# A change to a kernel

A Trainium2 kernel in raw Bass. Each change is traced through the code before it is run; then its result is given, and at the end why.

## The inputs

From the reference program:

~~~python
kernel_name = 'mk_gnn_ffn_d2_gnn_r16_ad7b88'
~~~

The reference program's inputs, by name, type and shape:

~~~text
x: float32 [6250, 256]
src: int32 [100000]
dst: int32 [100000]
edge_weight: float32 [100000]
L0_gnn_W: float32 [256, 256]
L0_gnn_bias: float32 [256]
L0_gnn_gamma: float32 [256]
L0_gnn_beta: float32 [256]
L0_ffn_attention_mask: float32 [8, 1, 1, 256]
L0_ffn_wr: float32 [256, 1]
L0_ffn_br: float32 [1]
L0_ffn_w1: float32 [256, 1024]
L0_ffn_b1: float32 [1024]
L0_ffn_w2: float32 [1024, 256]
L0_ffn_b2: float32 [256]
L1_gnn_W1: float32 [256, 256]
L1_gnn_b1: float32 [256]
L1_gnn_W2: float32 [256, 256]
L1_gnn_b2: float32 [256]
L1_gnn_eps: float32 [1]
L1_gnn_offset: float32 [256]
L1_gnn_scale: float32 [256]
L1_ffn_Wr: float32 [256, 8]
L1_ffn_br: float32 [8]
L1_ffn_ln_g: float32 [8, 256]
L1_ffn_ln_b: float32 [8, 256]
L1_ffn_W1: float32 [8, 256, 1024]
L1_ffn_b1: float32 [8, 1024]
L1_ffn_W2: float32 [8, 1024, 256]
L1_ffn_b2: float32 [8, 256]
~~~

## The kernel

This version passes the check below. Parts that the changes do not touch are left out, as marked.

~~~python
from contextlib import ExitStack, contextmanager
import concourse.bass as bass
from concourse import mybir
ALU = mybir.AluOpType
ACT = mybir.ActivationFunctionType
AX = mybir.AxisListType
F32 = mybir.dt.float32
I32 = mybir.dt.int32
U32 = mybir.dt.uint32
F32R = mybir.dt.float32r
BF16 = mybir.dt.bfloat16
P = 128
# ... lines 13 to 23 left out
BLK = 6 * GC
# ... lines 25 to 30 left out
CHUNKS = -(-(E + NT * (RUN - 1)) // P)
SLOTS = CHUNKS + NT - 1
# ... lines 33 to 36 left out
STEPS = SLOTS // GB
RING = 56
SLOT_COLUMNS = -(-SLOTS // P)
BANK = 512
# ... lines 41 to 43 left out
NE = 8
# ... lines 45 to 52 left out
assert EP * EJ == E and NG * GC == EJ and RUNS_D * RUN * P < BIG and CHUNKS % GSEM == 0 and SLOTS % GB == 0 and RING % GSEM == 0 and NT % GROUP == 0 and GROUPS % 2 == 1
# ... lines 54 to 59 left out
        self.engine, self.sem, self.base, self.n = engine, sem, 0, 0
# ... lines 61 to 74 left out
        engine.wait_ge(sem, value)
def build(nc, x, src, dst, edge_weight, g0_w, g0_bias, g0_gamma, g0_beta, f0_wr_in, f0_br, f0_w1, f0_b1_in, f0_w2, f0_b2_in,
          g1_w1, g1_b1, g1_w2, g1_b2, g1_eps, g1_offset, g1_scale, m_wr, m_br, m_g, m_b, m_w1, m_b1, m_w2, m_b2, out):
    dram = lambda name, shape, dt=F32: nc.dram_tensor(name, shape, dt, kind="Internal").ap()
# ... lines 79 to 87 stand in the diff
    by_node = lambda a: a[0:(NT - 1) * P, :].rearrange("(t p) d -> p t d", p=P)
    ctx = ExitStack()
    with ctx:
        def sem(name):
            return ctx.enter_context(nc.semaphore(name))
        def sb(name, shape, dt=F32, at=None):
            return (at or ctx).enter_context(nc.sbuf_tensor(name, shape, dt))
        s = Steps(nc.vector, sem("vector_step"))
        dma_open = sem("indirect_dma_open")
        psum = ctx.enter_context(nc.psum_tensor("psum", [P, 8, BANK], F32))
        X = sb("X", [P, NT + 1, D])
        ident = sb("ident", [P, P])
        columns = sb("columns", [P, P])
        before = sb("before", [P, P])
        ones = sb("ones", [P, P])
        last_nodes = sb("last_nodes", [P, 1])
        part = sb("part", [P, 1])
        slot_tile, slot_ring = sb("slot_tile", [1, SLOTS], I32), sb("slot_ring", [1, SLOTS], I32)
        step_rank, tile_of_rank = sb("step_rank", [1, STEPS], I32), sb("tile_of_rank", [1, TP], I32)
# ... lines 107 to 112 left out
        expert = sb("expert", [1, P], I32)
        tile_pairs = sb("tile_pairs", [P, 1], I32)
# ... lines 115 to 117 left out
        def split_product(pe, to, a_hi, a_lo, b_hi, b_lo, first, last):
            pe.matmul(to, a_hi, b_hi, start=first, stop=False)
            pe.matmul(to, a_hi, b_lo, start=False, stop=False)
            return pe.matmul(to, a_lo, b_hi, start=False, stop=last)
# ... lines 122 to 150 left out
        def row_moments(dve, steps):
            moments_of(dve, steps, slice(0, NT))
# ... lines 153 to 160 left out
        def normalise_tile(dve, to, rows, t):
            return dve.tensor_scalar(to, row(rows, t), moments[:, bass.ds(t, 1), 0], rstd[:, bass.ds(t, 1)],
                                     ALU.subtract, ALU.mult)
        graph = ctx.enter_context(ExitStack())
        with ExitStack() as scope, nc.Block() as block:
            here = lambda name, shape, dt=F32: sb(name, shape, dt, scope)
# ... lines 167 to 173 stand in the diff
            field_ints = at_early("field_ints", [P, 2, 4 * P], I32, 6 * SLOTS + 14 * P)
            ends_i = here("ends_i", [P, 2, EJ], I32)
            src_i, dst_i = ends_i[:, 0, :], ends_i[:, 1, :]
            fields = here("fields", [P, 2, EJ])
# ... lines 178 to 180 left out
            tile_i = code.bitcast(I32)
# ... lines 182 to 190 left out
            padded_i = here("padded_i", [P, NT], I32)
# ... lines 192 to 196 left out
            tile_size, size_of_rank, end_of_rank, first_of_rank = (here(w, [P, TP]) for w in ("tile_size", "size_of_rank", "end_of_rank", "first_of_rank"))
            own_order, rank = here("own_order", [P, 1]), here("rank", [P, 1])
            tile_first = here("tile_first", [P, 1])
            end_i, last_slot = here("end_i", [P, NT], I32), here("last_slot", [P, NT])
            rank_tile_f, rank_tile_i = here("rank_tile_f", [P, TP]), here("rank_tile_i", [P, TP], I32)
            rise = here("rise", [P, 3, NT])
            slot_values = here("slot_values", [P, 3, SLOT_COLUMNS])
            slot_columns = here("slot_columns", [P, 6, SLOT_COLUMNS])
            slot_rank, slot_tile_f, ring_no, slot_lo, slot_hi, slot_row = (slot_columns[:, f, :] for f in range(6))
            chunk_of_slot = here("chunk_of_slot", [P, SLOT_COLUMNS])
# ... lines 207 to 209 left out
            slot_no = here("slot_no", [P, SLOT_COLUMNS])
# ... lines 211 to 213 left out
            passed = over[:, 0:SLOT_COLUMNS * NT].rearrange("p (k t) -> p k t", t=NT)
            passed_of = over[:, SLOT_COLUMNS * NT:2 * SLOT_COLUMNS * NT].rearrange("p (k t) -> p k t", t=NT)
            ring_start = here("ring_start", [P, CHUNKS // RING])
            moved = here("moved", [P, EG, RUNS_D])
            place = here("place", [P, NG, RUNS_D], I32)
            slot_i, high_i = here("slot_i", [P, 2, GC], I32), here("high_i", [P, 2, GC], I32)
            at_i, at_b = here("at_i", [P, 2, 2, GC], I32), here("at_b", [P, 2, 2, GC], BF16)
            row_i, column_i = at_i[:, 0, :, :], at_i[:, 1, :, :]
# ... lines 222 to 228 stand in the diff
            rec = here("rec", [P, RECS, RUNS_D, RUN, 2])
            xn = here("xn", [P, 4, D])
            tile_size_wide, tile_wide = xn[:, 0, 0:P], xn[:, 0, P:2 * P]
            size_order, rank_hot, smaller, first_wide = (xn[:, 1, 64 * i:64 * i + NT] for i in range(4))
            minus_mean = here("minus_mean", [P, NT])
            small_i = value[:].rearrange("p u k f c j -> p (u k f c j)").bitcast(I32)[:, 0:2 * P + NBLK * NG]
# ... lines 235 to 243 left out
            consts_done, hot_done = sem("consts_done"), sem("hot_done")
            counts_made, counts_kept = sem("counts_made"), sem("counts_kept")
            COLUMN_TOTALS, SAME_GROUP, GROUP_TOTALS, SUMS_OVER_GROUPS, RANKED_TILES, FIRSTS, BASES = 1, 2, 3, 5, 7, 8, 9
# ... lines 247 to 253 stand in the diff
            ranked, slots_read = sem("ranked"), sem("slots_read")
            to_row_ready = sem("to_row_ready")
            permuted, rec_kept = sem("permuted"), sem("rec_kept")
# ... lines 257 to 262 left out
                return min(BLK, EJ - b * BLK)
            def base_bank(b):
                return psum[0:TP, 4 + b // 4, b % 4 * BLK:b % 4 * BLK + columns_of(b)]
            def chunk_groups(k):
# ... lines 267 to 272 stand in the diff
            @block.sync
            def _(sp):
                sp.dma_start(src_i[0:EP, :], src.rearrange("(p j) -> p j", j=EJ)).then_inc(src_in, 16)
                sp.dma_start(dst_i[0:EP, :], dst.rearrange("(p j) -> p j", j=EJ)).then_inc(rest_in, 16)
# ... lines 277 to 286 left out
                for t in range(NT):
                    sp.wait_ge(xn_ready, t + 1)
                    sp.dma_start(table[0][t * P:(t + 1) * P, :], xn[:, t % 4, :]).then_inc(stored[t % 4], 16)
                sp.wait_ge(map_kept, 1)
# ... lines 291 to 298 stand in the diff
                    sp.dma_start(to[:], of.rearrange("(a k) -> a k", a=1)).then_inc(map_in, 16)
                for u in range(2):
                    sp.wait_ge(scattered[u], 16 * RUNS_D * (NG // 2))
                for u in range(4):
                    sp.wait_ge(stored[u], 16 * (NT // 4 + (u < NT % 4)))
                sp.wait_ge(map_in, 64)
            @block.gpsimd
            def _(pool):
# ... lines 307 to 309 left out
                pool.iota(small_i[:, P + 8:P + 8 + SLOT_COLUMNS], [[P, SLOT_COLUMNS]], base=0, channel_multiplier=1).then_inc(iota_done, 1)
# ... lines 311 to 328 left out
            def _(dve):
# ... lines 330 to 335 left out
                s(dve.tensor_copy(slot_no[:], small_i[:, P + 8:P + 8 + SLOT_COLUMNS]))
                s(dve.tensor_copy(run_no[:], small_i[:, P + 16:P + 16 + RUNS_D]))
                s(dve.tensor_scalar(ident[:], columns[:], part[:, 0:1], None, ALU.is_equal))
                s(dve.tensor_scalar(before[:], columns[:], part[:, 0:1], None, ALU.is_gt))
                s(dve.memset(ones[:], 1.0))
                s(dve.tensor_scalar(last_nodes[:], part[:], float(NLAST), None, ALU.is_lt))
                group_v = group_of[:].rearrange("p b g -> p (b g)")
                s(dve.tensor_copy(group_v, small_i[:, 2 * P:2 * P + NBLK * NG]))
                s(dve.tensor_scalar(over[:, 0:NBLK * NG], group_v, float(1 - GC), None, ALU.is_ge))
                s(dve.scalar_tensor_tensor(group_v, group_v, 0.0, over[:, 0:NBLK * NG],
                                           ALU.is_le, ALU.mult))
                s(dve.tensor_copy(in_group[0:NG, :], tile_i[0:NG, :]))
                s(dve.tensor_scalar(over[0:NG, :], in_group[0:NG, :], float(1 - GC), None, ALU.is_ge))
                s(dve.scalar_tensor_tensor(in_group[0:NG, :], in_group[0:NG, :], 0.0,
                                           over[0:NG, :], ALU.is_le, ALU.mult))
                dve.engine_nop().then_inc(consts_done, 1)
                s(dve.scalar_tensor_tensor(ranker_f[:], ident[:], float(BIG), before[:], ALU.mult, ALU.add))
                s(dve.tensor_scalar(off_edges[:], part[:], float(EP), None, ALU.is_ge))
# ... lines 354 to 357 left out
                s(dve.memset(shift[:], float(TRASH)))
                s(dve.memset(rank_tile_f[:], float(NT)))
# ... lines 360 to 363 left out
                for t in range(NT):
                    dve.tensor_scalar(hot[0:EP, t, :], tile_b[0:EP, :], float(t), None, ALU.is_equal).then_inc(hot_done, 1)
# ... lines 366 to 373 left out
                s(dve.scalar_tensor_tensor(code[0:EP, :], dst_i[0:EP, :], float(P), src_i[0:EP, :], ALU.mult, ALU.add))
# ... lines 375 to 384 left out
                s(dve.tensor_scalar(padded_i[0:NG, :], total[0:NG, 0:NT], float(RUN - 1), None, ALU.add))
# ... lines 386 to 389 left out
                dve.tensor_scalar(run_slot[0:NG, 0:NT], first_run[0:NG, :], float(RUN), None, ALU.mult).then_inc(counts_kept, 1)
                dve.wait_ge(counts_kept, RUNS_KNOWN)
                dve.wait_ge(counts_made, SUMS_OVER_GROUPS)
                s(dve.tensor_scalar(tile_size_wide[0:NT, :], psum[0:NT, 3, 64:64 + P], float(RUN - 1), None, ALU.add))
# ... lines 394 to 397 left out
                dve.tensor_scalar(rank_hot[0:NT, :], columns[0:NT, 0:NT], rank[0:NT, 0:1], None, ALU.is_equal).then_inc(tiles_ordered, 1)
# ... lines 399 to 406 left out
                dve.tensor_scalar(first_wide[0:NT, :], ident[0:NT, 0:NT], tile_first[0:NT, 0:1], None, ALU.mult).then_inc(tiles_ordered, 1)
# ... lines 408 to 414 left out
                for bank, n in ((4, 4 * BLK), (5, EJ - 4 * BLK)):
                    at = slice((bank - 4) * 4 * BLK, (bank - 4) * 4 * BLK + n)
                    dve.tensor_tensor(base_lo[0:TP, at], psum[0:TP, bank, 0:n], base_hi[0:TP, at], ALU.subtract).then_inc(lo_kept, 1)
# ... lines 418 to 421 left out
                def spread_edges(k):
                    n = chunk_groups(k)
                    dve.tensor_tensor(spread[0:NG, 0:n, :], edges[0:NG, :].unsqueeze(1).to_broadcast([NG, n, 2 * (NT + 1)]),
                                      ident[0:NG, EG * k:EG * k + n].unsqueeze(2).to_broadcast([NG, n, 2 * (NT + 1)]),
                                      ALU.mult).then_inc(spread_ready, 1)
                def place_runs(k):
# ... lines 428 to 432 left out
                    s(dve.tensor_tensor(reached, of[:, :, 0:NT + 1].unsqueeze(2).to_broadcast(four),
                                        run_no[:].unsqueeze(1).unsqueeze(3).to_broadcast(four), ALU.is_le))
                    s(dve.tensor_tensor(reached, reached, of[:, :, NT + 1:2 * (NT + 1)].unsqueeze(2).to_broadcast(four), ALU.mult))
                    s(dve.tensor_reduce(moved[:, 0:n, :], reached, AX.X, ALU.add))
                    dve.scalar_tensor_tensor(place[:, EG * k:EG * k + n, :], run_no[:].unsqueeze(1).to_broadcast([P, n, RUNS_D]), float(RUN),
# ... lines 438 to 441 left out
                def order_slots():
# ... lines 443 to 450 left out
                    wide = [P, SLOT_COLUMNS, NT]
                    s(dve.tensor_tensor(passed, slot_no[:].unsqueeze(2).to_broadcast(wide), last_slot[:].unsqueeze(1).to_broadcast(wide), ALU.is_gt))
                    s(dve.tensor_reduce(slot_rank, passed, AX.X, ALU.add))
                    for f in range(3):
                        s(dve.tensor_tensor(passed_of, passed, rise[:, f, :].unsqueeze(1).to_broadcast(wide), ALU.mult))
                        s(dve.tensor_reduce(slot_values[:, f, :], passed_of, AX.X, ALU.add))
                    s(dve.tensor_tensor(chunk_of_slot[:], slot_no[:], slot_rank, ALU.subtract))
                    s(dve.tensor_scalar(chunk_of_slot[:], chunk_of_slot[:], float(CHUNKS - 1), None, ALU.min))
                    s(dve.tensor_scalar(slot_row, slot_rank, -1.0, part[:, 0:1], ALU.mult, ALU.add))
                    s(dve.scalar_tensor_tensor(slot_lo, chunk_of_slot[:], -float(P), slot_values[:, 0, :], ALU.mult, ALU.add))
# ... lines 461 to 463 left out
                    past_ring = passed_of[:, :, 0:rings]
                    s(dve.tensor_scalar(ring_start[:], columns[:, 1:1 + rings], float(RING), None, ALU.mult))
                    s(dve.tensor_tensor(past_ring, chunk_of_slot[:].unsqueeze(2).to_broadcast([P, SLOT_COLUMNS, rings]),
                                        ring_start[:].unsqueeze(1).to_broadcast([P, SLOT_COLUMNS, rings]), ALU.is_ge))
# ... lines 468 to 478 stand in the diff
                    dve.tensor_reduce(slot_i[0:EP, u, :], psum[0:EP, 2 * u:2 * u + 2, 0:GC * TB].rearrange("p b (j t) -> p j b t", t=TB),
                                      AX.XY, ALU.max).then_inc(slots_read, 1)
                def keep_records(g):
# ... lines 482 to 486 left out
                for g in range(NG):
                    u = g % 2
                    if u == 0:
# ... lines 490 to 496 left out
                        for v in range(2):
                            ins = dve.tensor_tensor(to_column[0:EP, v], column_b[0:EP, v, :].unsqueeze(1).to_broadcast([EP, SLOT_C, GC]),
                                                    column_table[0:EP], ALU.is_equal)
# ... lines 500 to 503 left out
                    for k in range(PARTS):
                        dve.tensor_tensor(value[0:EP, u, k], to_column[0:EP, u].unsqueeze(1).to_broadcast(shape),
                                          parts[k][0:EP, :, g * GC:(g + 1) * GC].unsqueeze(2).to_broadcast(shape), ALU.mult)
                    for q in range(ROW_PIECES):
                        of = slice(q * GC // ROW_PIECES, (q + 1) * GC // ROW_PIECES)
                        dve.tensor_tensor(to_row[0:EP, u, :, of], row_b[0:EP, u, of].unsqueeze(1).to_broadcast([EP, P, GC // ROW_PIECES]),
                                          row_table[0:EP], ALU.is_equal).then_inc(to_row_ready, 1)
# ... lines 511 to 526 left out
            def _(act):
                act.wait_ge(consts_done, 1)
                act.copy(row_table[:], columns[:].unsqueeze(2).to_broadcast([P, P, GC // ROW_PIECES])).then_inc(parts_made, 1)
                act.copy(column_table[:], columns[:, 0:SLOT_C].unsqueeze(2).to_broadcast([P, SLOT_C, GC])).then_inc(parts_made, 1)
                act.wait_ge(fields_left, 1)
                act.copy(part_hi[0:EP], fields[0:EP]).then_inc(parts_made, 1)
                act.wait_ge(fields_left, 2)
                act.copy(part_mid[0:EP], fields[0:EP]).then_inc(parts_made, 1)
                act.wait_ge(counts_made, BASES)
                act.copy(base_hi[0:TP, 0:4 * BLK], psum[0:TP, 4, 0:4 * BLK]).then_inc(hi_kept, 1)
                act.copy(base_hi[0:TP, 4 * BLK:EJ], psum[0:TP, 5, 0:EJ - 4 * BLK]).then_inc(hi_kept, 1)
                for g in range(NG):
# ... lines 539 to 542 left out
                        act.wait_ge(scale_ready, 1)
                    for t in tiles_in(g):
                        if t >= 4:
                            act.wait_ge(stored[t % 4], 16 * (t // 4))
# ... lines 547 to 553 stand in the diff
                    pe.wait_ge(hot_done, t + 1)
                    for b in range(NBLK):
                        ins = pe.matmul(psum[0:columns_of(b), 0, b * 64 + t:b * 64 + t + 1], hot[0:EP, t, b * BLK:b * BLK + columns_of(b)],
                                        ones_b[0:EP, :], start=True, stop=True)
# ... lines 558 to 598 left out
                for g in range(NG):
# ... lines 600 to 607 left out
                            pe.wait_ge(to_row_ready, ROW_PIECES * g + j * ROW_PIECES // GC + 1)
                        ins = pe.matmul(sums_of(u), to_row[0:EP, u, :, j], value[0:EP, u, :, :, :, j].rearrange("p k f c -> p (k f c)"),
                                        start=j == 0, stop=j == GC - 1)
                    ins.then_inc(permuted, 1)
# ... lines 612 to 618 stand in the diff
        finish_tile = sb("finish_tile", [1, STEPS], I32, at=graph)
        def edge_fields(scope, name):
            return (sb(name + "source", [P, CHUNKS], I32, at=scope), sb(name + "local", [P, SLOTS], at=scope), sb(name + "weight", [P, SLOTS], at=scope))
        HB = HM // P
# ... lines 623 to 625 left out
        later = (later_field("source", CHUNKS, I32, 0), later_field("local", SLOTS, F32, CHUNKS), later_field("weight", SLOTS, F32, CHUNKS + SLOTS))
# ... lines 627 to 629 left out
        node_stats = sb("node_stats", [P, KD, NT + 1, 6], at=norm_scope)
        assert nc.sbuf_base >= later_fields + 4 * (CHUNKS + 2 * SLOTS)
# ... lines 632 to 637 left out
        class EdgeFields:
# ... lines 639 to 653 left out
            def keep(self, sp):
                sp.wait_ge(self.weights_made, 2)
                for of, to in zip((source, local, weight), kept_fields):
                    sp.dma_start(to, of[:]).then_inc(self.fields_out, 16)
                sp.wait_ge(self.fields_out, 48)
            def turn(self, pe):
                for b in range(7):
# ... lines 661 to 663 left out
                    ins = pe.transpose(psum[:, b // 4, b % 4 * P:b % 4 * P + n], rows[0:n, b, 0:2 * P:2], ident[0:n, 0:n])
                    if b in (3, 6):
                        ins.then_inc(self.turned, 1)
                for b in range(7):
                    n, own = self.rows_of(b, SLOTS), self.rows_of(b, CHUNKS)
                    for f in range(2):
                        to = psum[:, 2 + 2 * f + b // 4, b % 4 * P:b % 4 * P + n]
                        ins = pe.matmul(to, rows[0:own, b, f:2 * P:2], chunk_hot[0:own, 0, b * P:b * P + n], start=True, stop=b == 0)
                        if b > 0:
                            ins = pe.matmul(to, rows[:, b - 1, f:2 * P:2], chunk_hot[:, 1, b * P:b * P + n], start=False, stop=True)
                    if b in (3, 6):
                        ins.then_inc(self.slots_turned, 1)
            def make(self, dve):
                code_i, local_i = self.code_i, self.local_i
                for h, (start, end) in enumerate(self.halves(CHUNKS)):
# ... lines 679 to 685 left out
                for h, (start, end) in enumerate(self.halves(SLOTS)):
# ... lines 687 to 693 left out
                    dve.tensor_tensor(weight[:, start:end], psum[:, 4 + h, 0:n], in_slot[:, start:end], ALU.mult).then_inc(self.weights_made, 1)
                dve.wait_ge(self.locals_made, 2)
                dve.wait_ge(self.weights_made, 2)
        class FinishedTile:
# ... lines 698 to 700 left out
            def stage(self, act, k, t):
                wait(act, self.turned, k)
                act.copy(self.rows[:], row(A, t)).then_inc(self.staged, 1)
            def turn(self, pe, k, bank_free, times):
                wait(pe, bank_free, times)
                pe.wait_ge(self.staged, k + 1)
                for i in range(KD):
                    ins = pe.transpose(psum[:, 7, i * P:(i + 1) * P], self.rows[:, i * P:(i + 1) * P], ident[:])
                ins.then_inc(self.turned, 1)
        class NodeRows:
# ... lines 711 to 721 left out
            def keep_turned(self, act, k):
                act.wait_ge(self.tile.turned, k + 1)
                act.copy(self.xt[:].rearrange("p k n -> p (k n)"), psum[:, 7, 0:D]).then_inc(self.xt_out, 1)
# ... lines 725 to 742 left out
            def keep_across(self, act, k, t):
                act.wait_ge(self.counted, k + 1)
                act.sem_inc(dma_open, 1)
                act.copy(row(A, t), psum[:, 7, D:2 * D]).then_inc(self.across_out, 1)
        class GraphTiles:
# ... lines 748 to 773 left out
            def load(self, sp):
# ... lines 775 to 778 left out
                sp.dma_start(self.scale[:], g1_scale.partition_broadcast(P)).then_inc(self.loaded, 16)
                sp.dma_start(self.offset[:], g1_offset.partition_broadcast(P)).then_inc(self.loaded, 16)
                sp.dma_start(self.wr[:], m_wr.rearrange("(k p) n -> p k n", p=P)).then_inc(self.loaded, 16)
                sp.dma_start(router_bias[:], m_br.partition_broadcast(P)).then_inc(self.loaded, 16)
            def turn(self, pe, k):
                self.tile.turn(pe, k, self.made_out, k)
            def keep_turned(self, act, k):
                act.wait_ge(self.tile.turned, k + 1)
                act.copy(self.xt[:].rearrange("p k n -> p (k n)"), psum[:, 7, 0:D]).then_inc(self.xt_out, 1)
# ... lines 788 to 863 left out
            def turn_normal(self, pe, k):
                pe.wait_ge(self.normal_ready, k + 1)
                wait(pe, self.normal_out, k)
                for i in range(KD):
                    ins = pe.transpose(psum[:, self.BANK_OF, i * P:(i + 1) * P], self.normal[:, i * P:(i + 1) * P], ident[:])
                ins.then_inc(self.normal_turned, 1)
            def keep_normal_turned(self, act, k):
                act.wait_ge(self.normal_turned, k + 1)
                wait(act, self.scored, k)
                act.copy(self.normal_t[:], psum[:, self.BANK_OF, 0:D]).then_inc(self.normal_out, 1)
# ... lines 874 to 885 left out
        def order_finishes(dve):
# ... lines 887 to 891 left out
            s(dve.scalar_tensor_tensor(complete[:], finished[:, 0:STEPS], -float(NT), complete[:], ALU.add, ALU.mult))
            s(dve.tensor_scalar(finish_tile[:, 0:STEPS], complete[:], float(NT), None, ALU.add))
        gathered = [sem(f"gathered{u}") for u in range(8)]
        def aggregate(rows, name, through_mlp, source, local, weight):
# ... lines 896 to 898 left out
            with ExitStack() as scope, nc.Block() as block:
# ... lines 900 to 908 left out
                def first_slot_after(q):
                    return next(first for first in range(0, SLOTS, GSEM) if landed_by(first) >= q)
# ... lines 911 to 915 left out
                def tile_to_finish(n, engine):
                    of_tiles = "the order is clamped to the tiles"
# ... lines 918 to 924 left out
                def _(sp):
# ... lines 926 to 928 left out
                    if not through_mlp:
                        edges.keep(sp)
                        for to, of in ((f0_gamma, g0_gamma), (f0_beta, g0_beta), (f0_bias, g0_bias), (f0_b1, f0_b1_in)):
                            sp.dma_start(to[:], of).then_inc(params, 16)
                        for to, of in ((f0_wr, f0_wr_in), (f0_br_row, f0_br), (f0_eps, g1_eps)):
                            sp.dma_start(to[:], of.partition_broadcast(P)).then_inc(params, 16)
                        sp.dma_start(f0_b2[:], f0_b2_in.partition_broadcast(2)).then_inc(params, 16)
# ... lines 936 to 960 left out
                def _(dve):
                    def make_routes(n, g):
                        for j in range(g * GSEM, (g + 1) * GSEM):
                            ins = dve.tensor_scalar(route[:, (n * GB + j) % (GB + GSEM), :], columns[:], local[:, n * GB + j:n * GB + j + 1],
                                                    weight[:, n * GB + j:n * GB + j + 1], ALU.is_equal, ALU.mult)
                        ins.then_inc(routed, 1)
                    def add_sums(n, g):
                        first = n * GB + g * GSEM
                        _, tiles = nc.values_load_multi_w_load_instructions(
                            slot_tile[0:1, first:first + GSEM], engines=(mybir.EngineType.DVE,), min_val=0, max_val=NT - 1,
                            skip_runtime_bounds_check_because="the map is clamped to the tiles")
                        if n + 1 < STEPS:
                            make_routes(n + 1, g)
                        for j in range(GSEM):
                            c = first + j
                            to = row(A, tiles[j])
# ... lines 977 to 979 left out
                            dve.tensor_tensor(to, to, sums_of(c), ALU.add).then_inc(added, 1)
# ... lines 981 to 1021 left out
                def _(pe):
# ... lines 1023 to 1027 left out
                    for n in range(STEPS):
                        u = n % 2
                        for g in range(GROUPS_OF):
# ... lines 1031 to 1035 left out
                            _, at = nc.values_load_multi_w_load_instructions(
                                slot_ring[0:1, first:first + GSEM], engines=(mybir.EngineType.PE,), min_val=0, max_val=RING - 1,
                                skip_runtime_bounds_check_because="the ring's places are below its size")
                            for j in range(g * GSEM, (g + 1) * GSEM):
# ... lines 1040 to 1042 left out
                                ins = pe.matmul(sums_of(c), route[:, c % (GB + GSEM), :], row(got, at[j % GSEM]), start=True, stop=True)
# ... lines 1044 to 1071 left out
                def _(act):
# ... lines 1073 to 1094 left out
                    if through_mlp:
# ... lines 1096 to 1098 left out
                        act.wait_ge(added, SLOTS + 1)
# ... lines 1100 to 1114 left out
                    else:
                        act.wait_ge(added, SLOTS + 1)
# ... lines 1117 to 1125 left out
        with nc.Block() as block:
# ... lines 1127 to 1144 left out
            guess = here("guess", [P, 2 * PER_STEP], I32)
# ... lines 1146 to 1179 left out
            class TopK:
                PRODUCTS = 12
                def __init__(self):
                    of = lambda what, shape, dt=F32: here("topk_" + what, shape, dt)
                    self.valid, self.sign, self.key = of("valid", [P, NT]), of("sign", [P, NT], I32), of("key", [P, NT], I32)
                    self.half_i, self.hi, self.lo = of("half_i", [P, NT], I32), of("hi", [P, NT]), of("lo", [P, NT])
# ... lines 1186 to 1199 left out
                def search(self, dve, s):
                    valid, sign, key, half_i, hi, lo = self.valid, self.sign, self.key, self.half_i, self.hi, self.lo
                    junk, cand, hits, want = self.junk, self.cand, self.hits, self.want
                    above, equal, rank, colsum = self.above, self.equal, self.rank, self.colsum
                    w_i = wgt[:].bitcast(I32)
# ... lines 1205 to 1207 left out
                    s(dve.tensor_copy(hi[:], half_i[:]))
                    s(dve.tensor_scalar(half_i[:], key[:], 0xFFFF, None, ALU.bitwise_and))
                    s(dve.tensor_copy(lo[:], half_i[:]))
                    s(dve.scalar_tensor_tensor(hi[:], hi[:], 1.0, valid[:], ALU.add, ALU.mult))
                    s(dve.tensor_scalar(hi[:], hi[:], -1.0, None, ALU.add))
                    def find(keys, T, at):
                        wide = [P, DIGITS, NT]
                        for d in range(4):
                            unit = float(16 ** (3 - d))
                            s(dve.tensor_scalar(cand[:], columns[:, 1:1 + DIGITS], unit, T[:, 0:1], ALU.mult, ALU.add))
                            s(dve.tensor_tensor(self.reached[:], keys[:].unsqueeze(1).to_broadcast(wide),
                                                cand[:].unsqueeze(2).to_broadcast(wide), ALU.is_ge))
                            dve.tensor_reduce(hits[:], self.reached[:], AX.X, ALU.add).then_inc(counted, 1)
                            dve.wait_ge(counted_all, at + d + 1)
# ... lines 1222 to 1224 left out
                    find(hi, self.T_hi, 0)
                    dve.tensor_scalar(above[:], hi[:], self.T_hi[:, 0:1], 0.0, ALU.is_gt, ALU.add,
# ... lines 1227 to 1229 left out
                    s(dve.tensor_scalar(equal[:], hi[:], self.T_hi[:, 0:1], None, ALU.is_equal))
                    s(dve.scalar_tensor_tensor(lo[:], lo[:], 1.0, equal[:], ALU.add, ALU.mult))
                    s(dve.tensor_scalar(lo[:], lo[:], -1.0, None, ALU.add))
                    find(lo, self.T_lo, 5)
                    s(dve.tensor_scalar(equal[:], lo[:], self.T_lo[:, 0:1], None, ALU.is_equal))
                    dve.tensor_scalar(junk[:], lo[:], self.T_lo[:, 0:1], 0.0, ALU.is_gt, ALU.add,
# ... lines 1236 to 1249 left out
            def _(sp):
                sp.dma_start(w2[:].rearrange("p (k n) -> p k n", k=HB), f0_w2.rearrange("(k p) n -> p k n", p=P)).then_inc(loaded, 16)
                table_rows = table[1].rearrange("(t p) d -> p t d", p=P)
                for m in range(UNITS):
                    if m == UNITS - 3:
                        sp.wait_ge(hid, HB * UNITS)
                        for to, of in zip(later, kept_fields):
                            sp.dma_start(to[:], of).then_inc(loaded, 16)
# ... lines 1258 to 1263 left out
            def _(pe):
                def turn_back(p):
                    pe.wait_ge(active, KD * (1 + -(-p // PER_STEP)))
                    wait(pe, summed, p - 1)
                    for j, t in enumerate(tiles_in(p)):
                        for k in range(KD):
                            ins = pe.transpose(psum[:, BACK[p % 2], j * D + k * P:j * D + (k + 1) * P], A[:, t, k * P:(k + 1) * P], ident[:])
                    ins.then_inc(back, 1)
                def turn(p):
                    pe.wait_ge(normal, tiles_in(p).stop)
                    wait(pe, kept, p)
                    for j in range(len(tiles_in(p))):
                        for k in range(KD):
                            ins = pe.transpose(psum[:, FORTH, j * D + k * P:j * D + (k + 1) * P], normal_of(p)[:, j, k * P:(k + 1) * P], ident[:])
# ... lines 1278 to 1283 left out
                def first_product(n, m):
                    u = m % 2
                    pe.wait_ge(x_ready, m + 1)
                    for b in range(HB):
                        at_b = m * HB + b
                        wait(pe, hid_out, at_b - 2)
                        for k in range(KD):
                            at_w = slice((k * HB + b) * P, (k * HB + b + 1) * P)
# ... lines 1292 to 1306 left out
                def second_product(n, m):
                    u = m % 2
                    pe.wait_ge(h_split, (m + 1) * 4)
                    for j in range(2):
                        wait(pe, made_out, 2 * m + (j - 1))
                        for b in range(HB):
                            at_h = slice(b * MT + j * P, b * MT + (j + 1) * P)
                            at_w = slice(b * D, (b + 1) * D)
# ... lines 1315 to 1336 left out
            def _(act):
# ... lines 1338 to 1345 left out
                def keep_turned(p):
                    act.wait_ge(turned, p + 1)
                    act.copy(pair_of(A, p), psum[:, FORTH, 0:len(tiles_in(p)) * D].rearrange("p (j d) -> p j d", d=D)).then_inc(kept, 1)
                def round_x(m):
                    act.wait_ge(kept, m + 1)
                    wait(act, hid, HB * (m - 1))
                    act.copy(by_tile(xt_hi[:, m % 2, :, :]), unit_of(m)).then_inc(x_hi_ready, 1)
                def hidden(n, m):
                    wait(act, made, 2 * (m - 1))
                    for q in range(4):
# ... lines 1356 to 1361 left out
                        of = slice(q * QUARTER, (q + 1) * QUARTER)
                        act.wait_ge(hid_out, m * HB + (q + 1) * (HB // 4))
                        act.copy(ht_hi[:, m % 2, of], ht[:, of]).then_inc(h_hi, 1)
# ... lines 1365 to 1374 left out
                def keep_made(m):
                    act.wait_ge(x_ready, m + 1)
                    for j in range(2):
                        scale_rows(m, j)
                        act.wait_ge(made, 2 * m + (j + 1))
                        act.copy(A[:, 2 * m + j, :], psum[:, MADE + j, 0:D]).then_inc(made_out, 1)
                        for i in turns_behind(m, j):
                            keep_turned(i)
                act.copy(w1_hi[:], w1[:]).then_inc(high, 1)
# ... lines 1384 to 1393 left out
                act.copy(w2_hi[:], w2[:]).then_inc(high, 1)
                act.copy(b2_hi[:], b2[:]).then_inc(high, 1)
                act.copy(ones_r[:], ones[0:2, :]).then_inc(high, 1)
# ... lines 1397 to 1406 left out
            def _(pool):
# ... lines 1408 to 1412 left out
                for n in range(-1, UNITS):
                    if n + 1 < UNITS:
                        m = n + 1
                        for q in range(4):
                            of = slice(q * QUARTER, (q + 1) * QUARTER)
# ... lines 1418 to 1422 left out
            def _(dve):
# ... lines 1424 to 1439 left out
                s(dve.memset(topk.want[:], float(TOPK)))
                s(dve.memset(topk.T_hi[:], 0.0))
                s(dve.memset(topk.T_lo[:], 0.0))
                def sum_and_moments(p):
# ... lines 1444 to 1448 left out
                    for j, t in enumerate(tiles):
                        ins = dve.bn_stats(stat[:, j, :], X[:, t, :])
                    s(ins)
                    for j, t in enumerate(tiles):
                        ins = dve.bn_aggr(moments[:, t, :], stat[:, j, :])
                    s(ins)
                def inverse_roots(first, end):
                    of = slice(2 * first, min(2 * end, NT))
# ... lines 1457 to 1459 left out
                    s(dve.tensor_scalar(i, v.bitcast(I32), 1, None, ALU.logical_shift_right))
                    s(dve.tensor_scalar(y.bitcast(I32), i, -1.0, float(MAGIC), ALU.mult, ALU.add))
# ... lines 1462 to 1465 left out
                def normalise(p):
                    wait(dve, turned, p - 1)
                    for j, t in enumerate(tiles_in(p)):
                        normalise_tile(dve, normal_of(p)[:, j, :], X, t).then_inc(normal, 1)
                    dve.wait_ge(normal, tiles_in(p).stop)
                    for j, t in enumerate(tiles_in(p)):
# ... lines 1472 to 1501 left out
                def add_made(m):
# ... lines 1503 to 1508 left out
                    for j, t in enumerate(tiles):
                        ins = dve.bn_stats(stat[:, j, :], X[:, t, :])
                    s(ins)
                    for j, t in enumerate(tiles):
                        ins = dve.bn_aggr(moments[:, t, :], stat[:, j, :])
                    s(ins)
                def normalise_made(m):
                    tiles = tiles_in(m)
                    wait(dve, stored, m - 1)
                    for j, t in enumerate(tiles):
# ... lines 1519 to 1531 left out
        sb("later_fields", [P, -(-(later_fields - nc.sbuf_base) // 4) + CHUNKS + 2 * SLOTS], at=field_scope)
# ... lines 1533 to 1536 left out
        node_of = sb("node_of", [P, SC], I32)
        home_of = sb("home_of", [P, SC], I32)
        share_of = sb("share_of", [P, SC])
        with ExitStack() as scope, nc.Block() as block:
# ... lines 1541 to 1550 left out
            nodes, homes = here("nodes", [P, 2, 2], I32), here("homes", [P, 2, 2], I32)
# ... lines 1552 to 1560 left out
            def early(what, shape, dt=F32):
# ... lines 1562 to 1564 left out
                at, routing_at[0] = routing_at[0], routing_at[0] + (size + 31) // 32 * 32
                assert routing_at[0] <= inner_end
                return nc.alloc_sbuf_tensor_at("r_" + what, shape, dt, offset=at)
            C = 2 * NT
# ... lines 1569 to 1574 left out
            count, ntile_i, ntile = early("count", [P, NE]), early("ntile_i", [P, NE], I32), early("ntile", [P, NE])
            tiles_upto, first = early("tiles_upto", [P, NE]), early("first", [P, NE])
            past, exp_f = early("past", [P, NE]), early("exp_f", [P, 1])
            at = early("at", [P, C, NE])
            slot_f, slot, slot_part = early("slot_f", [P, C]), early("slot", [P, C], I32), early("slot_part", [P, C], I32)
# ... lines 1580 to 1604 left out
            def rounds(engine, start, work, loop=None):
                def at(n, u, left):
# ... lines 1607 to 1612 left out
                for n in range(start, 2):
                    work(at(n, n % 2, 4))
# ... lines 1615 to 1625 left out
            def _(sp):
# ... lines 1627 to 1642 left out
                sp.dma_start(b2[:].rearrange("p e n -> p (e n)"), m_b2.rearrange("e n -> (e n)").partition_broadcast(P)).then_inc(params, 16)
# ... lines 1644 to 1654 left out
            def _(pool):
# ... lines 1656 to 1685 left out
                for j in range(2):
                    pool.tensor_scalar(past_end[:, j:j + 1], part[:], float((NT + j) * P + 1), None, ALU.add).then_inc(prepared, 1)
# ... lines 1688 to 1700 left out
            def _(pe):
# ... lines 1702 to 1746 left out
                pe.matmul(psum[0:1, 7, 0:P], exp_f[:], ident[:], start=True, stop=True).then_inc(ranked, 1)
# ... lines 1748 to 1763 left out
            def _(dve):
# ... lines 1765 to 1843 left out
                dve.tensor_scalar(exp_f[:], exp_f[:], float(NE - 1), None, ALU.min).then_inc(chosen, 1)
# ... lines 1845 to 1866 left out
                def map_and_shares():
# ... lines 1868 to 1872 left out
                    dve.tensor_scalar(tile_pairs[:], tile_pairs[:], float(-PEELED), None, ALU.add).then_inc(chosen, 1)
# ... lines 1874 to 1890 left out
            def _(act):
# ... lines 1892 to 1895 left out
                def work(part):
                    if part(1):
# ... lines 1898 to 1900 left out
                        for q in range(4):
# ... lines 1902 to 1908 left out
                            act.copy(ht_hi[:, u, of], ht[:, of]).then_inc(h_hi, 1)
                    if part(2):
# ... lines 1911 to 1913 left out
                        act.copy(w1_hi[:, u, :], w1[:, u, :]).then_inc(w1_hi_ready, 1)
# ... lines 1915 to 1917 left out
                    if part(1):
# ... lines 1919 to 1921 left out
                        act.copy(w2_hi[:, u, :], w2[:, u, :]).then_inc(w2_hi_ready, 1)
# ... lines 1923 to 1925 left out
                for g in range(GROUPS):
# ... lines 1927 to 1931 left out
                    for i in range(GROUP):
                        act.activation(fields[:, u, 1, 2 * i:2 * i + 2, :].rearrange("p c h -> p (c h)"),
                                       is_hi[:, u, 2 * i:2 * i + 2, :].rearrange("p c h -> p (c h)"),
                                       ACT.Copy, scale=float(P * (g * GROUP + i))).then_inc(fields_ready, 1)
# ... lines 1936 to 1969 left out
~~~

## The check

Each version is built for the chip and then run in the instruction-level simulator with its race detector on. The run must end, and the outputs must be finite and agree with the reference within bounds. A version can fail by a data race, a semaphore race, a deadlock, NaN or inf, wrong values, a read of memory that it has not written, or a refusal by the build. The simulator fills memory that was never written with NaN and refuses most reads of bytes that still belong to an earlier tile.

## Change 1, to the kernel above

~~~diff
--- before.py
+++ after.py
@@ -79,9 +79,9 @@
     table = [dram("table0", (NT * P, D)), dram("table1", (NT * P, D))]
     records = dram("records", (2 * RECORDS,))
     kept_fields = [dram("edge_source", (P, CHUNKS), I32), dram("edge_local", (P, SLOTS)), dram("edge_weights", (P, SLOTS))]
-    slot_map = dram("slot_map", (6 * SLOT_COLUMNS, P), I32)
-    slot_rank_row, slot_tile_row, slot_ring_row, slot_lo_row, slot_hi_row, slot_row_row = (
-        slot_map[f * SLOT_COLUMNS:(f + 1) * SLOT_COLUMNS, :].rearrange("k p -> (k p)")[0:SLOTS] for f in range(6))
+    slot_map = dram("slot_map", (3 * SLOT_COLUMNS, P), I32)
+    slot_rank_row, slot_tile_row, slot_ring_row = (
+        slot_map[f * SLOT_COLUMNS:(f + 1) * SLOT_COLUMNS, :].rearrange("k p -> (k p)")[0:SLOTS] for f in range(3))
     tile_of_rank_row = dram("tile_of_rank_row", (TP,), I32)
     expert_table = dram("expert_table", ((NT + 1) * P, D + NE))
     expert_row = dram("expert_row", (P,), I32)
@@ -167,7 +167,6 @@
             ROW_PIECES, PARTS, RECS, STATS_PER, XN_FROM, XN_PER = 2, 3, 4, 7, 9, 2
             early = -(-(nc.sbuf_base + 18 * 4 * D) // 32) * 32
             at_early = lambda name, shape, dt, before: nc.alloc_sbuf_tensor_at(name, shape, dt, offset=early + 4 * before)
-            slot_bounds = at_early("slot_bounds", [P, 3, SLOTS], I32, 0)
             in_slot = at_early("in_slot", [P, SLOTS], F32, 3 * SLOTS)
             chunk_hot = at_early("chunk_hot", [P, 2, SLOTS], F32, 4 * SLOTS)
             rows = at_early("rows", [P, 7, 2 * P], F32, 6 * SLOTS)
@@ -222,7 +221,7 @@
             row_b, column_b = at_b[:, 0, :, :], at_b[:, 1, :, :]
             row_table = here("row_table", [P, P, GC // ROW_PIECES], BF16)
             column_table = here("column_table", [P, SLOT_C, GC], BF16)
-            slot_rows = row_table[0:6 * SLOT_COLUMNS].rearrange("p r j -> p (r j)").bitcast(I32)[:, 0:P]
+            slot_rows = row_table[0:3 * SLOT_COLUMNS].rearrange("p r j -> p (r j)").bitcast(I32)[:, 0:P]
             to_row = here("to_row", [P, 2, P, GC], BF16)
             to_column = here("to_column", [P, 2, SLOT_C, GC], BF16)
             value = here("value", [P, 2, PARTS, 2, SLOT_C, GC], BF16)
@@ -247,7 +246,7 @@
             COLUMNS_KEPT, GROUPS_KEPT, RUNS_KNOWN = 1, 2, 3
             hi_kept, lo_kept, bases_moved = sem("base_hi_kept"), sem("base_lo_kept"), sem("bases_moved")
             map_ready, map_turned, map_kept = sem("map_ready"), sem("map_turned"), sem("map_kept")
-            map_moved, map_in, bounds_in = sem("map_moved"), sem("map_in"), sem("slot_bounds_in")
+            map_moved, map_in, bounds_spread = sem("map_moved"), sem("map_in"), sem("slot_bounds_spread")
             tiles_ordered = sem("tiles_ordered")
             RANKS_KNOWN, FIRSTS_KNOWN = 1, 2
             spread_ready, edges_spread, placed = sem("spread_ready"), sem("edges_spread"), sem("placed")
@@ -267,6 +266,9 @@
                 return min(EG, NG - EG * k)
             def sums_of(u):
                 return psum[:, 5 + u, 0:PARTS * 2 * SLOT_C]
+            def bounds_of(f, h):
+                bank, at = (((0, 0), (1, 0)), ((2, 0), (3, 0)), ((4, 0), (7, P)))[f][h]
+                return psum[:, bank, at:at + min(BANK, SLOTS - h * BANK)]
             def tiles_in(g):
                 first = max(0, g - XN_FROM) * XN_PER
                 return range(first, min(NT, first + XN_PER)) if g >= XN_FROM else range(0)
@@ -291,8 +293,6 @@
                 sp.dma_start(slot_map, slot_rows).then_inc(map_moved, 16)
                 sp.dma_start(tile_of_rank_row.rearrange("(a r) -> a r", a=1), rank_tile_i[0:1, :]).then_inc(map_moved, 16)
                 sp.wait_ge(map_moved, 32)
-                for f, of in enumerate((slot_lo_row, slot_hi_row, slot_row_row)):
-                    sp.dma_start(slot_bounds[:, f, :], of.partition_broadcast(P)).then_inc(bounds_in, 16)
                 of_step = slot_rank_row.rearrange("(n g) -> n g", g=GB)[:, 0:1].rearrange("n a -> a n")
                 sp.dma_start(step_rank[:], of_step, allow_slow_non_contiguous=True).then_inc(map_in, 16)
                 for to, of in ((slot_tile, slot_tile_row), (slot_ring, slot_ring_row), (tile_of_rank, tile_of_rank_row)):
@@ -468,11 +468,14 @@
                     s(dve.tensor_reduce(ring_no, past_ring, AX.X, ALU.add))
                     s(dve.tensor_scalar(slot_tile_f, slot_values[:, 1, :], rank_tile_f[:, 0:1], None, ALU.add))
                     dve.scalar_tensor_tensor(ring_no, ring_no, -float(RING), chunk_of_slot[:], ALU.mult, ALU.add).then_inc(map_ready, 1)
-                    dve.wait_ge(bounds_in, 48)
-                    s(dve.tensor_scalar(in_slot[:], slot_bounds[:, 0, :], part[:, 0:1], None, ALU.is_le))
-                    s(dve.scalar_tensor_tensor(in_slot[:], slot_bounds[:, 1, :], part[:, 0:1], in_slot[:], ALU.is_gt, ALU.mult))
-                    s(dve.tensor_scalar(chunk_hot[:, 0, :], slot_bounds[:, 2, :], part[:, 0:1], None, ALU.is_equal))
-                    s(dve.tensor_scalar(chunk_hot[:, 1, :], slot_bounds[:, 2, :], float(P), part[:, 0:1], ALU.add, ALU.is_equal))
+                    for h in range(2):
+                        of = slice(h * BANK, min(SLOTS, (h + 1) * BANK))
+                        lo, hi, first = (bounds_of(f, h) for f in range(3))
+                        dve.wait_ge(bounds_spread, h + 1)
+                        s(dve.tensor_scalar(in_slot[:, of], lo, part[:, 0:1], None, ALU.is_le))
+                        s(dve.scalar_tensor_tensor(in_slot[:, of], hi, part[:, 0:1], in_slot[:, of], ALU.is_gt, ALU.mult))
+                        s(dve.tensor_scalar(chunk_hot[:, 0, of], first, part[:, 0:1], None, ALU.is_equal))
+                        s(dve.tensor_scalar(chunk_hot[:, 1, of], first, float(P), part[:, 0:1], ALU.add, ALU.is_equal))
                 def read_slots(g):
                     u = g % 2
                     dve.wait_ge(ranked, g + 1)
@@ -547,7 +550,7 @@
                         act.activation(xn[:, t % 4, :], row(X, t), ACT.Identity, bias=minus_mean[:, t:t + 1],
                                        scale=rstd[:, t:t + 1]).then_inc(xn_ready, 1)
                 act.wait_ge(map_turned, 1)
-                act.copy(slot_rows, psum[0:6 * SLOT_COLUMNS, 7, 0:P]).then_inc(map_kept, 1)
+                act.copy(slot_rows, psum[0:3 * SLOT_COLUMNS, 7, 0:P]).then_inc(map_kept, 1)
             @block.tensor
             def _(pe):
                 for t in range(NT):
@@ -612,7 +615,15 @@
                     if g % EG == 0 and g // EG + 1 < NG // EG:
                         edges_of(g // EG + 1)
                 pe.wait_ge(map_ready, 1)
-                pe.transpose(psum[0:6 * SLOT_COLUMNS, 7, 0:P], slot_columns[:].rearrange("p f k -> p (f k)"), ident[:]).then_inc(map_turned, 1)
+                pe.transpose(psum[0:3 * SLOT_COLUMNS, 7, 0:P], slot_columns[:, 0:3, :].rearrange("p f k -> p (f k)"), ident[:]).then_inc(map_turned, 1)
+                for h in range(2):
+                    for f in range(3):
+                        to = bounds_of(f, h)
+                        for k in range(4 * h, min(SLOT_COLUMNS, 4 * h + 4)):
+                            n = min(P, SLOTS - k * P)
+                            ins = pe.matmul(to[:, (k - 4 * h) * P:(k - 4 * h) * P + n], slot_columns[:, 3 + f, k:k + 1].to_broadcast([P, P]),
+                                            ident[:, 0:n], start=True, stop=True)
+                    ins.then_inc(bounds_spread, 1)
         A = sb("A", [P, 2 * UNITS, D], at=graph)
         complete = sb("complete", [1, STEPS], at=graph)
         finished = sb("finished", [1, STEPS + 1], at=graph)
~~~

### Trace

1. Hunks in order.
   - DRAM `slot_map` shrinks from 6 to 3 `SLOT_COLUMNS` blocks, and the names `slot_lo_row`, `slot_hi_row` and `slot_row_row` go.
   - `slot_bounds` goes. `in_slot`, `chunk_hot` and `rows` keep their offsets.
   - `slot_rows`, over `row_table`, shrinks to 3 * SLOT_COLUMNS partitions.
   - Semaphore `bounds_in` becomes `bounds_spread`.
   - `bounds_of(f, h)` is new, over banks 0 to 4 and bank 7 from column P.
   - SP loses three broadcast loads.
   - DVE reads the bounds from PSUM in two halves.
   - ACT copies fewer PSUM rows.
   - PE transposes three fields, then runs broadcast matmuls that increment `bounds_spread`.

2. Sizes. `rows` is `[P, 7, 2 * P]` and `turn` runs `for b in range(7)` over `SLOTS` and `CHUNKS`. The printed assertions do not give SLOTS directly, but seven blocks of 128 put it in 769 to 896, so SLOT_COLUMNS = 7. The old map used 42 rows and the new one uses 21. `slot_rows` takes partitions 0 to 20, the ACT source is `psum[0:21, 7, 0:P]`, and `slot_map` is (21, 128). All three agree.

3. Field order. `slot_rank, slot_tile_f, ring_no, slot_lo, slot_hi, slot_row` are fields 0 to 5. The transpose of `slot_columns[:, 0:3, :]` gives rows f*7+k, which match the three remaining DRAM rows. The matmuls use `3 + f`, so f=0 is lo, f=1 is hi and f=2 is row. DVE unpacks `lo, hi, first` in the same order. This closes.

4. Bounds of `bounds_of`. For h=0 the width is min(512, SLOTS) = 512 at column 0 of banks 0, 2 and 4. For h=1 the width is SLOTS-512, at most 384. Banks 1 and 3 start at 0. Bank 7 starts at 128, so it ends at or below 512. No slice crosses a bank.

5. Matmul loops.
   - h=0: k = 0..3, each n=128, writing columns 0, 128, 256 and 384.
   - h=1: k = 4, 5, 6; the last has n = SLOTS-768, from 1 to 128.
   - Together the writes cover exactly the width that DVE reads, so no unwritten PSUM word is read.

6. Values. The stationary operand has slot_columns[p, 3+f, k] in every column, and the moving operand is `ident[p, n]`. The output [m, n] is the sum over p of value[p] * ident[p, n] = value[n], the same on all partitions m. That is the former partition broadcast of row k*128+n. Could a bad value in an unused slot spread through 0*NaN? `slot_no` comes from an iota over all P partitions and SLOT_COLUMNS, and `chunk_of_slot`, `slot_row` and `slot_lo` are computed with full-width operations. The values are small integers, and each sum has one nonzero product by 1.0. Losing the I32 rounding leaves them unchanged.

7. Accumulation flags. Every matmul has `start=True, stop=True`. Per the Trainium skill on PSUM, a first matmul clears the bank's bits but not its data, so earlier 128-column pieces of a bank survive. In bank 7 the clear leaves the transpose result in 0:P intact as well.

8. Operand legality. Output is fp32 in PSUM, K=128, M=128, N at most 128. The stationary pattern steps one row in dim 0 and 0 in the free dim, both within an ordinary pattern. On DVE, `tensor_scalar` takes one PSUM input, and `scalar_tensor_tensor` takes `hi` from PSUM and `in_slot` from SBUF: one PSUM tensor only. `part` is an SBUF pointer scalar. Outputs are fp32 SBUF.

9. Are banks 0 to 3 free when PE writes them? `read_slots` reads `2 * u:2 * u + 2` on DVE. PE's last group waits on `to_row_ready`, issued on DVE after the data from `slots_read` is consumed, and then on `map_ready`. VectorE is strict FIFO and `map_ready` comes late in `order_slots`. Could DVE issue `order_slots` before its group loop? The old body waited on `bounds_in`, whose source was PE's transpose after PE's whole loop. An early call would already have deadlocked, so the call stands after the slot work that PE needs. Records use banks 5 and 6, which the new code avoids. Bank 4's `base_hi` and `base_lo` reads precede edge spreading.

10. DVE against PE between halves. DVE reads banks 0, 2 and 4 after `bounds_spread` = 1 while PE writes 1, 3 and 7. The banks are disjoint. The second half waits for 2, incremented by the last matmul of h=1; matmuls complete in program order. Both counts are reachable: two increments, waits 1 and 2.

11. ACT against PE in bank 7. After `map_turned`, ACT reads `psum[0:21, 7, 0:P]`. PE does not wait for `map_kept`. It runs 12 matmuls of h=0 and 6 in banks 1 and 3, then writes bank 7 from column 128. The bytes are disjoint, but the bank and quadrant 0 are shared, and the skill's PSUM page says such a pair collides if simultaneous. Nothing by semaphore orders them. Is overlap likely? The ACT copy is 128 elements, about 0.3 µs. Eighteen fp32 matmuls of up to 128 columns at 56 to 107 ns or more each take over 1 µs, and ACT has finished its `xn` work well before the last PE group. The accesses are therefore apart in time on the expected schedule, though not by a guarantee.

12. Aliasing of `in_slot` and `chunk_hot`. They are placed by fixed offset over scoped tensors. The old `bounds_in` wait also came after PE's read of `slot_columns`, after SP's read of `slot_rows`, and after the load of `rank_tile_i`. DVE may now write sooner, during those reads. Do they share bytes? The offsets are 3 to 6 SLOTS words past `early`, itself 18*4*D bytes past the base. The large tensors allocated between `fields` and `slot_columns` are on left-out lines, so this stays undecided; no printed line shows an overlap.

13. SP. With three loads gone, `map_in` still receives four increments of 16 and the end waits for 64. The remaining `map_moved` wait of 32 matches its two stores. `slot_bounds` and `bounds_in` have no printed remaining use. No wait is left without its source.

14. Weighing. Values, shapes, coverage and semaphore counts close. The riskiest new access is PE's write of bank 7 from column P beside ACT's read of 0:P. Its bytes are disjoint and 18 matmuls separate the two, so a pass is the likelier outcome. A bank conflict at bank 7, or a race through the aliased `in_slot`, is the main way it could fail.

Verdict before the run: it passes the check (chance of passing: 64 in 100).

### Result

The version failed with a data race.

~~~text
PsumBankConflict: PSUM bank conflict (core 0): PE WRITE(psum) and the earlier Activation READ(psum) both use PSUM bank 7, partitions 0-31, and nothing orders them: the earlier instruction is Activation instruction #57 and engine PE is only synchronized with Activation instructions through #7.
Prior Instruction I-1872 : ACT TensorCopy wait:S[map_turned]>=1 out=[dt.int32@row_table_set:[[640, 21], [1, 128]]] in=[dt.float32@psum_set+3584:[[4096, 21], [1, 128]]]  update:S[map_kept]++1
Current Instruction I-3381 :  PE Matmult out=[dt.float32@psum_set+3712:[[4096, 128], [1, 128]]] in=[dt.float32@ident_set:[[128, 128], [1, 128]], dt.float32@slot_columns_set+39:[[42, 128], [0, 128]]] start_tensor_calc=True stop_tensor_calc=True tile_size=(128, 128) tile_position=(0, 0) 
~~~

## Trying a fix

Step 11 found it: Activation #57, I-1872, reads bank 7 at 3584 = 7 * 512, and PE's I-3381 writes 3712 = 3584 + P for field 5, k = 4. The change added that write without a wait; PE must wait for `map_kept`, ahead of both halves, which also orders DVE's writes after ACT.

~~~diff
--- before.py
+++ after.py
@@ -617,4 +617,5 @@
                 pe.wait_ge(map_ready, 1)
                 pe.transpose(psum[0:3 * SLOT_COLUMNS, 7, 0:P], slot_columns[:, 0:3, :].rearrange("p f k -> p (f k)"), ident[:]).then_inc(map_turned, 1)
+                pe.wait_ge(map_kept, 1)
                 for h in range(2):
                     for f in range(3):
~~~

`map_kept` is raised by the ACT copy itself, so every broadcast matmul then follows the read of bank 7. ACT needs only `map_turned`, already issued by PE, so no cycle arises, and SP's wait on the same count is unaffected. The remaining risk is `in_slot` or `chunk_hot` lying over a tensor that an SP transfer still reads; the old wait on loads covered that. No printed line shows such an overlap, so a pass is likely. Chance of passing: 83 in 100.

The patched version passed the check.

The run confirms that PE's wait for `map_kept` cures the conflict; the patched version was not run on a chip. It orders more than needed: 18 matmuls outside bank 7 also lose their overlap with ACT's copy. The printed code shows no second place to mend.

## Why change 1 failed

The rule that decides the case is in the message, which names bank and partitions, and in the Trainium skill on PSUM: two engines on one bank and quadrant collide whatever the columns. Before the change PE's transpose was its last printed write to bank 7 in this block, so nothing of PE's followed ACT's copy there. By the skill, a chip running both at once raises `PSUM_COLLISION` and can return wrong data to the reader.

The trace in hindsight. Step 11 said "Nothing by semaphore orders them." It then let estimated time stand in for an order, and step 14 forecast a pass. The count of 18 preceding matmuls is right, but a distance in instructions orders nothing. The claim that "ACT has finished its `xn` work well before the last PE group" was unchecked. The printed `act.wait_ge(stored[t % 4], 16 * (t // 4))` ties ACT to DMA completions, so ACT can be late.

Step 9's "Bank 4's `base_hi` and `base_lo` reads precede edge spreading" fits the printed order on DVE, where the `base_lo` reads stand before `spread_edges` is even defined; the waits that tie ACT and PE to it are on left-out lines. Step 6 names no writer for `slot_hi`, whose line is left out. Step 12 speaks of "the load of `rank_tile_i`", but SP's printed transfer is a store from it. The step's suspicion, `in_slot` written early, is only partly tested: in the patched version DVE's writes come after ACT's copy, but still with no wait for SP's stores, and the check did not object.

To carry over. When a change makes an engine read or write a PSUM bank that another engine also reads or writes, look for semaphore waits, direct or through a chain, that order the two accesses wherever they share a 32-partition quadrant. Disjoint columns or a run of earlier instructions do not replace that order.
